# Early first expert units inside the attention tail, with PSUM banks reassigned and the router's steps moved into the expert loop

A Trainium2 kernel in raw Bass, reviewed for correctness before it was run.

## The reference

~~~python
import numpy as np
import jax
import jax.numpy as jnp
def _softmax(x, axis=-1):
    return jax.nn.softmax(x, axis=axis)
def _gelu(x):
    return jax.nn.gelu(x, approximate=True)
def _silu(x):
    return jax.nn.silu(x)
def _sigmoid(x):
    return jax.nn.sigmoid(x)
def _layernorm(x, axis=-1, eps=1e-05):
    m = jnp.mean(x, axis=axis, keepdims=True)
    v = jnp.var(x, axis=axis, keepdims=True)
    return (x - m) / jnp.sqrt(v + eps)
def _scatter_add(tgt, idx, src, axis=0):
    return tgt.at[idx].add(src)
def _segment_sum(src, seg, n):
    return jax.ops.segment_sum(src, seg, n)
kernel_name = 'mk_adaln_d1_jaxref_r8_f0658d'
def setup_inputs(seed: int=0):
    np.random.seed(seed)
    _w = jnp.asarray
    def _L0_attn_setup():
        import jax, jax.numpy as jnp
        import numpy as np
        import math
        DIM = 256
        HEAD_DIM = 128
        NUM_HEADS = DIM // HEAD_DIM
        D_H = HEAD_DIM
        B = 2
        L = 512
        BASE_LR = 0.01
        BASE_LR_INV = BASE_LR + math.log(-math.expm1(-BASE_LR))
        NS_COEFFS = [(4.0848, -6.8946, 2.927), (3.9505, -6.3029, 2.6377), (3.7418, -5.5913, 2.3037), (2.8769, -3.1427, 1.2046), (2.8366, -3.0525, 1.2012)]
        def _silu_backprop(dy, x):
            s = jax.nn.sigmoid(x)
            return dy * s * (1.0 + x * (1.0 - s))
        def _zeropower_ns5(G):
            X = G.astype(jnp.bfloat16)
            transposed = G.shape[1] > G.shape[2]
            if transposed:
                X = jnp.swapaxes(X, 1, 2)
            nrm = jnp.linalg.norm(X.astype(jnp.float32).reshape(X.shape[0], -1), axis=1)
            X = X / (nrm[:, None, None].astype(jnp.bfloat16) + 1e-07)
            for a, b, c in NS_COEFFS:
                A = X @ jnp.swapaxes(X, 1, 2)
                Bm = b * A + c * (A @ A)
                X = a * X + Bm @ X
            if transposed:
                X = jnp.swapaxes(X, 1, 2)
            return X.astype(jnp.float32)
        def _l2_norm(x):
            return x / (jnp.linalg.norm(x, axis=-1, keepdims=True) + 1e-05)
        def _rms_norm(x, w, eps=1e-05):
            return x * jax.lax.rsqrt(jnp.mean(x * x, axis=-1, keepdims=True) + eps) * w
        def _lact_swiglu(w0, w1, w2, q, k, v, lr0, lr1, lr2):
            w0_norm = jnp.linalg.norm(w0, axis=2, keepdims=True)
            w1_norm = jnp.linalg.norm(w1, axis=2, keepdims=True)
            w2_norm = jnp.linalg.norm(w2, axis=2, keepdims=True)
            qT = jnp.swapaxes(q, 1, 2)
            vT = jnp.swapaxes(v, 1, 2)
            kT = jnp.swapaxes(k, 1, 2)
            gate_before_act = w0 @ kT
            hidden_before_mul = w2 @ kT
            silu_gate = jax.nn.silu(gate_before_act)
            hidden = silu_gate * hidden_before_mul
            dhidden = jnp.swapaxes(w1, 1, 2) @ vT
            dhidden_before_mul = dhidden * silu_gate
            dgate = dhidden * hidden_before_mul
            dgate_before_act = _silu_backprop(dgate, gate_before_act)
            dw1 = vT @ (jnp.swapaxes(hidden, 1, 2) * lr1)
            dw0 = dgate_before_act @ (k * lr0)
            dw2 = dhidden_before_mul @ (k * lr2)
            w0 = _zeropower_ns5(dw0)
            w1 = _zeropower_ns5(dw1)
            w2 = _zeropower_ns5(dw2)
            w1 = w1 + dw1
            w0 = w0 + dw0
            w2 = w2 + dw2
            w0 = w0 / (jnp.linalg.norm(w0, axis=2, keepdims=True) + 1e-05) * w0_norm
            w1 = w1 / (jnp.linalg.norm(w1, axis=2, keepdims=True) + 1e-05) * w1_norm
            w2 = w2 / (jnp.linalg.norm(w2, axis=2, keepdims=True) + 1e-05) * w2_norm
            h = w2 @ qT
            g = jax.nn.silu(w0 @ qT)
            o = jnp.swapaxes(w1 @ (g * h), 1, 2)
            return o
        key = jax.random.key(seed)
        ks = jax.random.split(key, 8)
        x = jax.random.normal(ks[0], (B, L, DIM), jnp.float32)
        w_qkv = jax.random.normal(ks[1], (3 * DIM, DIM), jnp.float32) * DIM ** (-0.5)
        w_lr = jax.random.normal(ks[2], (3 * NUM_HEADS, DIM), jnp.float32) * DIM ** (-0.5)
        w_o = jax.random.normal(ks[3], (DIM, DIM), jnp.float32) * DIM ** (-0.5)
        w0 = jax.random.normal(ks[4], (NUM_HEADS, D_H, HEAD_DIM), jnp.float32) / math.sqrt(HEAD_DIM)
        w1 = jax.random.normal(ks[5], (NUM_HEADS, HEAD_DIM, D_H), jnp.float32) / math.sqrt(D_H)
        w2 = jax.random.normal(ks[6], (NUM_HEADS, D_H, HEAD_DIM), jnp.float32) / math.sqrt(HEAD_DIM)
        o_norm_w = jnp.ones((HEAD_DIM,), jnp.float32)
        return {'x': x, 'w_qkv': w_qkv, 'w_lr': w_lr, 'w_o': w_o, 'w0': w0, 'w1': w1, 'w2': w2, 'o_norm_w': o_norm_w}
    _L0_attn_in = _L0_attn_setup()
    def _L0_ffn_setup():
        import jax, jax.numpy as jnp
        import numpy as np
        from jax import lax
        H = 256
        I = 176
        E = 16
        TOP_K = 6
        IS = 2 * I
        def _swiglu(x, w13_, w2_):
            gu = x @ w13_.T
            g, u = jnp.split(gu, 2, axis=-1)
            return jax.nn.silu(g) * u @ w2_.T
        key = jax.random.key(seed)
        ks = jax.random.split(key, 6)
        return {'hidden_states': jax.random.normal(ks[0], (1, 256, H), jnp.float32), 'gate_w': jax.random.normal(ks[1], (E, H), jnp.float32) * 0.02, 'w13': jax.random.normal(ks[2], (E, 2 * I, H), jnp.float32) * 0.02, 'w2': jax.random.normal(ks[3], (E, H, I), jnp.float32) * 0.02, 'sw13': jax.random.normal(ks[4], (2 * IS, H), jnp.float32) * 0.02, 'sw2': jax.random.normal(ks[5], (H, IS), jnp.float32) * 0.02}
    _L0_ffn_in = _L0_ffn_setup()
    _L0_c = _w((lambda *s: np.random.randn(*s).astype(np.float32) * 0.05)(8, 256))
    _L0_wmod = _w((lambda *s: np.random.randn(*s).astype(np.float32) * 0.05)(256, 6 * 256) * 256 ** (-0.5))
    _d = {'L0_attn_x': _L0_attn_in['x'], 'L0_attn_w_qkv': _L0_attn_in['w_qkv'], 'L0_attn_w_lr': _L0_attn_in['w_lr'], 'L0_attn_w_o': _L0_attn_in['w_o'], 'L0_attn_w0': _L0_attn_in['w0'], 'L0_attn_w1': _L0_attn_in['w1'], 'L0_attn_w2': _L0_attn_in['w2'], 'L0_attn_o_norm_w': _L0_attn_in['o_norm_w'], 'L0_ffn_gate_w': _L0_ffn_in['gate_w'], 'L0_ffn_w13': _L0_ffn_in['w13'], 'L0_ffn_w2': _L0_ffn_in['w2'], 'L0_ffn_sw13': _L0_ffn_in['sw13'], 'L0_ffn_sw2': _L0_ffn_in['sw2'], 'L0_c': _L0_c, 'L0_wmod': _L0_wmod}
    _x0 = _d['L0_attn_x']
    _d['L0_attn_x'] = jax.random.normal(jax.random.fold_in(jax.random.key(seed), 1), (8, 256, 256), dtype=_x0.dtype)
    del _x0
    return _d
def reference(L0_attn_x, L0_attn_w_qkv, L0_attn_w_lr, L0_attn_w_o, L0_attn_w0, L0_attn_w1, L0_attn_w2, L0_attn_o_norm_w, L0_ffn_gate_w, L0_ffn_w13, L0_ffn_w2, L0_ffn_sw13, L0_ffn_sw2, L0_c, L0_wmod):
    def _L0_attn_ref(x, w_qkv, w_lr, w_o, w0, w1, w2, o_norm_w):
        import jax, jax.numpy as jnp
        import numpy as np
        import math
        DIM = 256
        HEAD_DIM = 128
        NUM_HEADS = DIM // HEAD_DIM
        D_H = HEAD_DIM
        B = 2
        L = 512
        BASE_LR = 0.01
        BASE_LR_INV = BASE_LR + math.log(-math.expm1(-BASE_LR))
        NS_COEFFS = [(4.0848, -6.8946, 2.927), (3.9505, -6.3029, 2.6377), (3.7418, -5.5913, 2.3037), (2.8769, -3.1427, 1.2046), (2.8366, -3.0525, 1.2012)]
        def _silu_backprop(dy, x):
            s = jax.nn.sigmoid(x)
            return dy * s * (1.0 + x * (1.0 - s))
        def _zeropower_ns5(G):
            X = G.astype(jnp.bfloat16)
            transposed = G.shape[1] > G.shape[2]
            if transposed:
                X = jnp.swapaxes(X, 1, 2)
            nrm = jnp.linalg.norm(X.astype(jnp.float32).reshape(X.shape[0], -1), axis=1)
            X = X / (nrm[:, None, None].astype(jnp.bfloat16) + 1e-07)
            for a, b, c in NS_COEFFS:
                A = X @ jnp.swapaxes(X, 1, 2)
                Bm = b * A + c * (A @ A)
                X = a * X + Bm @ X
            if transposed:
                X = jnp.swapaxes(X, 1, 2)
            return X.astype(jnp.float32)
        def _l2_norm(x):
            return x / (jnp.linalg.norm(x, axis=-1, keepdims=True) + 1e-05)
        def _rms_norm(x, w, eps=1e-05):
            return x * jax.lax.rsqrt(jnp.mean(x * x, axis=-1, keepdims=True) + eps) * w
        def _lact_swiglu(w0, w1, w2, q, k, v, lr0, lr1, lr2):
            w0_norm = jnp.linalg.norm(w0, axis=2, keepdims=True)
            w1_norm = jnp.linalg.norm(w1, axis=2, keepdims=True)
            w2_norm = jnp.linalg.norm(w2, axis=2, keepdims=True)
            qT = jnp.swapaxes(q, 1, 2)
            vT = jnp.swapaxes(v, 1, 2)
            kT = jnp.swapaxes(k, 1, 2)
            gate_before_act = w0 @ kT
            hidden_before_mul = w2 @ kT
            silu_gate = jax.nn.silu(gate_before_act)
            hidden = silu_gate * hidden_before_mul
            dhidden = jnp.swapaxes(w1, 1, 2) @ vT
            dhidden_before_mul = dhidden * silu_gate
            dgate = dhidden * hidden_before_mul
            dgate_before_act = _silu_backprop(dgate, gate_before_act)
            dw1 = vT @ (jnp.swapaxes(hidden, 1, 2) * lr1)
            dw0 = dgate_before_act @ (k * lr0)
            dw2 = dhidden_before_mul @ (k * lr2)
            w0 = _zeropower_ns5(dw0)
            w1 = _zeropower_ns5(dw1)
            w2 = _zeropower_ns5(dw2)
            w1 = w1 + dw1
            w0 = w0 + dw0
            w2 = w2 + dw2
            w0 = w0 / (jnp.linalg.norm(w0, axis=2, keepdims=True) + 1e-05) * w0_norm
            w1 = w1 / (jnp.linalg.norm(w1, axis=2, keepdims=True) + 1e-05) * w1_norm
            w2 = w2 / (jnp.linalg.norm(w2, axis=2, keepdims=True) + 1e-05) * w2_norm
            h = w2 @ qT
            g = jax.nn.silu(w0 @ qT)
            o = jnp.swapaxes(w1 @ (g * h), 1, 2)
            return o
        b, l, d = x.shape
        bh = b * NUM_HEADS
        qkv = jax.nn.silu(x @ w_qkv.T)
        qkv = qkv.reshape(b, l, 3, NUM_HEADS, HEAD_DIM)
        qkv = jnp.transpose(qkv, (2, 0, 3, 1, 4)).reshape(3, bh, l, HEAD_DIM)
        q, k, v = (qkv[0], qkv[1], qkv[2])
        q = _l2_norm(q)
        k = _l2_norm(k)
        lr = jax.nn.softplus(x @ w_lr.T + BASE_LR_INV)
        lr = lr.reshape(b, l, NUM_HEADS, 3, 1)
        lr = jnp.transpose(lr, (3, 0, 2, 1, 4)).reshape(3, bh, l, 1)
        lr0, lr1, lr2 = (lr[0], lr[1], lr[2])
        W0 = jnp.tile(w0, (b, 1, 1))
        W1 = jnp.tile(w1, (b, 1, 1))
        W2 = jnp.tile(w2, (b, 1, 1))
        o = _lact_swiglu(W0, W1, W2, q, k, v, lr0, lr1, lr2)
        o = _rms_norm(o, o_norm_w)
        o = o.reshape(b, NUM_HEADS, l, HEAD_DIM)
        o = jnp.transpose(o, (0, 2, 1, 3)).reshape(b, l, d)
        return o @ w_o.T
    def _L0_ffn_ref(hidden_states, gate_w, w13, w2, sw13, sw2):
        import jax, jax.numpy as jnp
        import numpy as np
        from jax import lax
        H = 256
        I = 176
        E = 16
        TOP_K = 6
        IS = 2 * I
        def _swiglu(x, w13_, w2_):
            gu = x @ w13_.T
            g, u = jnp.split(gu, 2, axis=-1)
            return jax.nn.silu(g) * u @ w2_.T
        B, S, Hd = hidden_states.shape
        x = hidden_states.reshape(-1, Hd)
        T = x.shape[0]
        scores = jax.nn.softmax(x @ gate_w.T, axis=-1)
        topk_w, topk_ids = lax.top_k(scores, TOP_K)
        topk_w = topk_w / (topk_w.sum(-1, keepdims=True) + 1e-20)
        combine = jnp.einsum('tk,tke->te', topk_w, jax.nn.one_hot(topk_ids, E, dtype=topk_w.dtype))
        def body(acc, ew):
            w13_e, w2_e, c_e = ew
            y = _swiglu(x, w13_e, w2_e)
            return (acc + c_e[:, None] * y, None)
        out, _ = lax.scan(body, jnp.zeros_like(x), (w13, w2, combine.T))
        out = out + _swiglu(x, sw13, sw2)
        return out.reshape(B, S, Hd)
    x = L0_attn_x
    mod = (_silu(L0_c) @ L0_wmod).reshape(L0_c.shape[0], 6, 1, -1)
    sa, ca, ga, sb, cb, gb = (mod[:, 0], mod[:, 1], mod[:, 2], mod[:, 3], mod[:, 4], mod[:, 5])
    ga = (2 * (ga >= 0) - 1) * jnp.maximum(jnp.abs(ga), 0.25)
    gb = (2 * (gb >= 0) - 1) * jnp.maximum(jnp.abs(gb), 0.25)
    h = _layernorm(x, axis=-1) * (1 + ca) + sa
    x = x + ga * _L0_attn_ref(h, L0_attn_w_qkv, L0_attn_w_lr, L0_attn_w_o, L0_attn_w0, L0_attn_w1, L0_attn_w2, L0_attn_o_norm_w)
    h = _layernorm(x, axis=-1) * (1 + cb) + sb
    x = x + gb * _L0_ffn_ref(h, L0_ffn_gate_w, L0_ffn_w13, L0_ffn_w2, L0_ffn_sw13, L0_ffn_sw2)
    return x
_drawn_inputs = setup_inputs
def setup_inputs(seed=0):
    import zlib
    import numpy as np
    out = dict(_drawn_inputs(seed))
    spreads = {'L0_attn_o_norm_w': (1.0, 0.2)}
    factors = {'L0_ffn_gate_w': 8.0,
     'L0_ffn_w13': 8.0,
     'L0_ffn_w2': 8.0,
     'L0_ffn_sw13': 8.0,
     'L0_ffn_sw2': 8.0}
    for name, (base, spread) in spreads.items():
        noise = np.random.default_rng([zlib.crc32(name.encode()), seed]).standard_normal(out[name].shape)
        drawn = base * np.exp(spread * noise) if base else spread * noise
        out[name] = jnp.asarray(drawn.astype(out[name].dtype))
    for name, factor in factors.items():
        out[name] = (out[name] * factor).astype(out[name].dtype)
    return out
~~~

## The kernel before

This version passed the check below.

Parts that the change does not touch are left out, as marked.

~~~python
import math
import struct
from contextlib import ExitStack
import concourse.bass as bass
from concourse import mybir
F32 = mybir.dt.float32
F32R = mybir.dt.float32r
BF16 = mybir.dt.bfloat16
ALU = mybir.AluOpType
ACT = mybir.ActivationFunctionType
AX = mybir.AxisListType
P = 128
B, L, D = 8, 256, 256
T = B * L
NT = T // P
TPB = L // P
BLK = 512
NBLK = T // BLK
KC = D // P
NH, HD = 2, 128
QKV = 3 * D
NLR = 3 * NH
NMAT = B * NH * 3
MPG = BLK // P
NGRP = NMAT // MPG
E, I, TOPK = 16, 176, 6
IS = 2 * I
ROWS = E * I + IS
CH = -(-ROWS // P)
CPG = 5
NWG = CH // CPG
COMBINE_AT = (2, 7)
LAG = 3
SHARED = -(-IS // P)
assert SHARED * P + E * I == CH * P
WCOLS = KC * 2 * P + D
LN_EPS = 1e-5
L2_EPS = 1e-5
BASE_LR = 0.01
BASE_LR_INV = BASE_LR + math.log(-math.expm1(-BASE_LR))
NS_COEFFS = [(4.0848, -6.8946, 2.927), (3.9505, -6.3029, 2.6377), (3.7418, -5.5913, 2.3037),
             (2.8769, -3.1427, 1.2046), (2.8366, -3.0525, 1.2012)]
NS_STEPS = len(NS_COEFFS)
SA, CA, GA, SB_, CB, GB = range(6)
LG0 = BLK // 4
def as_bf16(v):
    bits = struct.unpack("<I", struct.pack("<f", v))[0]
    bits = (bits + 0x7FFF + ((bits >> 16) & 1)) & 0xFFFF0000
    return struct.unpack("<f", struct.pack("<I", bits))[0]
NS = [tuple(as_bf16(v) for v in abc) for abc in NS_COEFFS]
def build(nc, x_d, c_d, wmod_d, qkvw_d, w02_d, w1_d, wnat_d, wo_d, onw_d, gate_d, ident_d, moew_d, comb_d, out_d):
    ctx = ExitStack()
    with ctx:
        def sem(name):
            return ctx.enter_context(nc.semaphore(name))
        top = [(nc.sbuf_base + 63) // 64 * 64]
        def region(nbytes):
            at = top[0]
            top[0] = at + (nbytes + 63) // 64 * 64
            assert top[0] <= nc.sbuf_usable_end, top[0] - nc.sbuf_usable_end
            return at
        def at(name, shape, dt, offset):
            return nc.alloc_sbuf_tensor_at(name, shape, dt, offset=offset)
        def sb(name, shape, dt):
            n = 1
            for s in shape[1:]:
                n *= s
            return at(name, shape, dt, region(n * (2 if dt == BF16 else 4)))
        K16 = T * 2 * 4
        R_x = region(K16)
# ... lines 71 to 79 left out
        R_wo = region(B * NH * D * 4)
        assert R_k == R_q + K16 and R_vT == R_kT + K16
        x = at("x", [P, NT, D], F32, R_x)
        qk = at("qk", [P, 2 * NH, NT, P], F32, R_q)
# ... lines 84 to 88 left out
        X = at("X", [P, NMAT, P], BF16, R_q)
        WT = at("WT", [P, NMAT, P], F32, R_kT)
        h2T = at("h2T", [P, KC, T], F32, R_qT)
        x1T = at("x1T", [P, KC, T], F32, R_x1T)
        h2hi = at("h2hi", [P, KC, T], F32R, R_x1T + K16)
        assert R_x1T + 2 * K16 == R_dw + NMAT * P * 4
        h2lo = at("h2lo", [P, KC, T], F32R, R_q)
        wog = at("wog", [P, B, NH, D], F32, R_wo)
        whi = [at("whi0", [P, CPG, WCOLS], F32R, R_k), at("whi1", [P, CPG, WCOLS], F32R, R_wo)]
        wlo = [at("wlo0", [P, CPG, WCOLS], F32R, R_v), at("wlo1", [P, CPG, WCOLS], F32R, R_x)]
        def carve(start, names):
            made, where = [], start
# ... lines 101 to 187 left out
        banks = [ctx.enter_context(nc.psum_tensor(f"ps{i}", [P, 2 * BLK], F32)) for i in range(4)]
        def bank(i):
            return banks[i // 2][:, (i % 2) * BLK:(i % 2 + 1) * BLK]
        S = {n: sem(n) for n in (
            "ld_xa", "ld_xb", "ld_xc", "ld_mod", "ld_mod2", "ld_id", "ld_qkv", "ld_c", "ld_wn", "ld_w", "ld_raw0", "ld_raw1", "st_out",
# ... lines 193 to 200 left out
            "gh_ps", "g_ok", "gh_ok", "o_ps", "o_ok", "osq_ok", "oss_ps", "oss_v", "rr_ok", "y_ps", "x1a", "x1_ok",
            "x1t_ps", "x1t_ok", "stat2", "agg2", "var2", "rs2_ok", "xn2_ok", "tr2_ps", "h2_ok", "hi_ok", "lo_ok",
            "lg_ps", "rt", "rt_sub", "rt_ex", "cmb_ok", "cmb_ps", "combT_ok", "st_comb", "ld_cw0", "ld_cw1", "ld_cw2",
            "w_hi", "w_prep", "e_up", "e_sg", "e_a", "e_p", "e_hi", "e_lo", "e_dn", "y_acc")}
        block = ctx.enter_context(nc.Block())
        def bc(ap, n):
            return ap.to_broadcast(list(ap.shape[:-1]) + [n])
        def gate_ps(i):
            return up_bank(i)[:, :, 0, :]
        def hid_ps(i):
            return up_bank(i)[:, :, 1, :]
        def up_bank(i):
            return banks[i][:, :].rearrange("p (m g d) -> p m g d", m=4, g=2)
        def dh_ps(i):
            return bank(4 + i).rearrange("p (m d) -> p m d", d=P)
        def xt_ps(m):
            return bank(6 + m % 2).bitcast(BF16)[:, 0:BLK].rearrange("p (a d) -> p a d", d=P)
        FIRST_T = [4, 5, 2, 3, 6, 7, 4, 5, 6, 7, 6, 7]
        def first_xt_ps(g):
            return bank(FIRST_T[g]).bitcast(BF16)[:, 0:BLK].rearrange("p (a d) -> p a d", d=P)
        def frob_ps(b):
            return bank(7)[:, 3 * P:3 * P + 6] if b < B - 2 else bank(3)[:, 0:6]
        NU = NWG * NBLK * CPG
        def unit(n):
            wg, blk, c = n // (NBLK * CPG), n // CPG % NBLK, n % CPG
            return wg, blk, c, slice(blk * BLK, (blk + 1) * BLK)
        def is_shared(n):
            return unit(n)[0] * CPG + unit(n)[2] < SHARED
        routed = [n for n in range(NU) if not is_shared(n)]
        turn = {n: k for k, n in enumerate(routed)}
        pieces = []
        for n in routed:
            r0 = (unit(n)[0] * CPG + unit(n)[2] - SHARED) * P
            experts = range(r0 // I, (r0 + P - 1) // I + 1)
            pieces.append([(e, max(0, e * I - r0), min(P, (e + 1) * I - r0)) for e in experts])
        loads = [sum(len(pieces[i]) for i in range(k % 3, k + 1, 3)) for k in range(len(routed))]
        def gate_bank(n):
            return bank(n % 3)
        def lin_bank(n):
            return bank(3 + n % 3)
        def comb_ps(half, i):
            n = COMBINE_AT[half] + 1
            return (gate_bank(n), lin_bank(n))[i][0:E, :]
        @block.sync
        def _(sp):
            sp.dma_start(cT[:, :, :], c_d).then_inc(S["ld_c"], 16)
            sp.dma_start(x[:, 0:4, :], x_d[:, 0:4, :]).then_inc(S["ld_xa"], 16)
            sp.dma_start(x[:, 4:8, :], x_d[:, 4:8, :]).then_inc(S["ld_xb"], 16)
            sp.dma_start(x[:, 8:, :], x_d[:, 8:, :]).then_inc(S["ld_xc"], 16)
            sp.dma_start(w02[:, :, :], w02_d).then_inc(S["ld_w"], 16)
            sp.dma_start(w1s[:, :, :], w1_d).then_inc(S["ld_w"], 16)
            sp.dma_start(gatew[:, :, :], gate_d).then_inc(S["ld_w"], 16)
            sp.wait_ge(S["dw_ps"], B)
            def weights(j):
                if j >= 2:
                    sp.wait_ge(S["w_prep"], j - 1)
                sp.dma_start(raw[:, j % 2, :], moew_d[:, j, :]).then_inc(S[f"ld_raw{j % 2}"], 16)
            for j in range(CPG):
                weights(j)
            for n in range(NU):
                wg, blk, c, tok = unit(n)
                for half in range(2):
                    if n == (0, 8)[half]:
                        sp.wait_ge(S["combT_ok"], 2 * (half + 1))
                        cols = slice(half * T // 2, (half + 1) * T // 2)
                        sp.dma_start(comb_d[:, cols], combT[:, cols]).then_inc(S["st_comb"], 16)
                        sp.wait_ge(S["st_comb"], 16 * (half + 1))
                if n in turn:
                    k = turn[n]
                    if k >= 3:
                        sp.wait_ge(S["e_p"], routed[k - 3] + 1)
                    else:
                        sp.wait_ge(S["y_ps"], NT)
                    for e, p0, p1 in pieces[k]:
                        sp.dma_start(cw[p0:p1, k % 3, :], comb_d[e, tok].partition_broadcast(p1 - p0)).then_inc(S[f"ld_cw{k % 3}"], 16)
                step = n % (NBLK * CPG) - 4
                if step >= 0 and step % 2 == 0 and step // 2 < CPG and wg + 1 < NWG:
                    weights((wg + 1) * CPG + step // 2)
            for i in range(NBLK):
                sp.wait_ge(S["y_acc"], 2 * KC * ((NWG - 1) * NBLK + i + 1))
                sp.dma_start(out_d[:, :, i * BLK:(i + 1) * BLK], x1T[:, :, i * BLK:(i + 1) * BLK]).then_inc(S["st_out"], 16)
            sp.wait_ge(S["st_out"], 16 * NBLK)
        @block.gpsimd
        def _(po):
# ... lines 285 to 296 left out
            for b in range(4):
                if b < 3:
                    inverse_deviation(b)
                h1_low(b)
            for blk in range(NBLK):
                tiles = slice(blk * 4, blk * 4 + 4)
                po.wait_ge(S["ss_ok"], 4 * (blk + 1))
                exps = half[:, 0:NH * 4].rearrange("p (a t) -> p a t", a=NH)
# ... lines 305 to 318 left out
            def frobenius(b):
                m = slice(6 * b, 6 * b + 6)
                po.wait_ge(S["f_sum"], b + 1)
                po.tensor_tensor(fnb[:, m], fsum[:, m], half[:, 0:6], ALU.pow).then_inc(S["f_norm"], 1)
# ... lines 323 to 347 left out
            def split_weights(j):
                wg, c = divmod(j, CPG)
                if c == 0:
# ... lines 351 to 356 left out
                    else:
                        po.wait_ge(S["e_dn"], (wg - 1) * NBLK * CPG)
                po.wait_ge(S[f"ld_raw{j % 2}"], 16 * (j // 2 + 1))
                po.tensor_copy(whi[wg % 2][:, c, :], raw[:, j % 2, :]).then_inc(S["w_hi"], 1)
                po.wait_ge(S["w_hi"], j + 1)
                po.tensor_tensor(wlo[wg % 2][:, c, :], raw[:, j % 2, :], whi[wg % 2][:, c, :].bitcast(F32),
                                 ALU.subtract).then_inc(S["w_prep"], 1)
            for j in range(CPG):
                split_weights(j)
# ... lines 366 to 393 left out
        def _(ac):
# ... lines 395 to 412 left out
            def turned_out(blk, kind):
                for h in range(NH):
                    n = blk * 6 + kind * NH + h
                    ac.wait_ge(S["at_ps"], n + 1)
                    dst = (vT, kT)[kind]
                    ac.activation(dst[:, h, blk * BLK:(blk + 1) * BLK], bank(2 + n % 2), ACT.Copy).then_inc(S["at_sb_a"], 1)
            def sigmoid(b):
                i = b % 2
# ... lines 421 to 428 left out
            for t in range(NT + 5):
# ... lines 430 to 441 left out
                if t == NT + 4:
                    for h in range(NH):
                        n = (NBLK - 1) * 6 + 2 * NH + h
                        ac.wait_ge(S["at_ps"], n + 1)
                        ac.activation(qT[:, h, (NBLK - 1) * BLK:], bank(2 + n % 2), ACT.Copy).then_inc(S["at_sb_v"], 1)
                if t == 3:
                    ac.wait_ge(S["ld_wn"], 48)
# ... lines 449 to 518 left out
            def row_squares(b):
                ac.wait_ge(S["w_ok"], (6 * b + 5) // MPG + 1)
                for m in range(6 * b, 6 * b + 6):
                    if m:
                        ac.wait_ge(S["rss_ok"], m)
                    ac.activation(junk[:, :], dw[:, m, :], ACT.Square, bias=zero[:, :], accum_out=rows[:, m:m + 1]).then_inc(S["rss_ok"], 1)
            def exponentials(half):
                tiles = slice(half * (NT // 2), (half + 1) * (NT // 2))
                ac.wait_ge(S["rt_sub"], half + 1)
                ac.activation(ex[:, tiles, :], ex[:, tiles, :], ACT.Exp, bias=zero[:, :]).then_inc(S["rt_ex"], 1)
            def combine_out(half):
                ac.wait_ge(S["cmb_ps"], half + 1)
                for i in range(2):
                    blk = 2 * half + i
                    ac.activation(combT[:, blk * BLK:(blk + 1) * BLK], comb_ps(half, i), ACT.Copy).then_inc(S["combT_ok"], 1)
            def gate_out(b):
                ac.wait_ge(S["gh_ps"], b + 1)
# ... lines 536 to 546 left out
            for s in range(B + 1):
# ... lines 548 to 555 left out
                    ac.activation(osq[:, b % 2, :, :], oT[:, b % 2, :, :], ACT.Square, bias=zero[:, :]).then_inc(S["osq_ok"], 1)
                if s + 1 < B:
                    gate_out(s + 1)
                if s == B - 2:
                    exponentials(0)
                b = s - 1
                if b >= 0:
                    tok = slice(b * L, (b + 1) * L)
                    ac.wait_ge(S["mod_sb"], 7)
                    ac.wait_ge(S["tr2_ps"], b + 1)
                    for c in range(KC):
                        ac.activation(h2T[:, c, tok], bank(1)[:, c * L:(c + 1) * L], ACT.Identity,
                                      scale=modc[:, CB, c, b:b + 1], bias=modc[:, SB_, c, b:b + 1]).then_inc(S["h2_ok"], 1)
                    ac.wait_ge(S["h2_ok"], KC * (b + 1))
                    ac.wait_ge(S["rss_ok"], min(NMAT, 6 * (b + 6)))
                    ac.activation(h2hi[:, :, tok], h2T[:, :, tok], ACT.Copy).then_inc(S["hi_ok"], 1)
                for b in {0: (4, 5), 1: (6,), 2: (7,)}.get(s, ()):
                    row_squares(b)
            exponentials(1)
            def high(n):
                ac.wait_ge(S["e_p"], n + 1)
                if n >= 4:
                    ac.wait_ge(S["e_dn"], n - 3)
                ac.activation(ahi[:, n % 4, :], pm[:, n % 3, :], ACT.Copy).then_inc(S["e_hi"], 1)
            for n in range(NU):
                if n in COMBINE_AT:
                    combine_out(COMBINE_AT.index(n))
                ac.wait_ge(S["e_up"], n + 1)
                if n >= 2:
                    ac.wait_ge(S["e_p"], n - 1)
                ac.activation(sgm[:, n % 2, :], gate_bank(n), ACT.Silu, bias=zero[:, :]).then_inc(S["e_sg"], 1)
                if n >= 1:
                    high(n - 1)
            high(NU - 1)
        @block.tensor
        def _(pe_):
            mm = pe_.matmul
            def modulation(js):
                for j in js:
                    for c in range(KC):
                        for kc in range(KC):
                            last = mm(bank(3)[:, (j * KC + c) * B:(j * KC + c + 1) * B],
                                      wmod[:, kc, j * D + c * P:j * D + (c + 1) * P], scT[:, kc, :], start=(kc == 0), stop=(kc == KC - 1))
                last.then_inc(S["mod_ps"], 1)
            def xn_turned(b):
                pe_.wait_ge(S["xn_ok"], TPB * (b + 1))
# ... lines 602 to 607 left out
            def gate_spread(b):
# ... lines 609 to 612 left out
                else:
                    pe_.wait_ge(S["gb_done"], b - 1)
                mm(bank(2 + b % 2)[:, 0:D], ohot[:, b, :], garow[:, :], start=True, stop=True).then_inc(S["gb_ps"], 1)
            def turned(blk, kind):
                if kind == 0:
# ... lines 618 to 620 left out
                for h in range(NH):
                    n = blk * 6 + kind * NH + h
                    if kind == 0 and blk == 0:
                        pe_.wait_ge(S["gb_done"], B)
                    elif kind == 0:
# ... lines 626 to 633 left out
            def fast_up(b):
# ... lines 635 to 640 left out
                elif b == 1:
                    pe_.wait_ge(S["at_sb_v"], NH * NBLK)
                    pe_.wait_ge(S["at_sb_a"], 2 * NH * NBLK)
                else:
                    pe_.wait_ge(S["b_dg"], b - 1)
                for tl in range(TPB):
                    for h in range(NH):
                        tok = (b * TPB + tl) * P
                        mm(up_bank(i)[:, tl * NH + h, :, :], kT[:, h, tok:tok + P],
                           w02[:, h, :].rearrange("p (g d) -> p g d", g=2), start=True, stop=True)
                        last = mm(dh_ps(i)[:, tl * NH + h, :], vT[:, h, tok:tok + P], w1s[:, h, :], start=True, stop=True)
                last.then_inc(S["up_ps"], 1)
            pe_.wait_ge(S["silu_c"], 1)
# ... lines 654 to 703 left out
            def frob_sums(b):
                pe_.wait_ge(S["f_ss"], 6 * (b + 1))
                mm(frob_ps(b), ones[:, :], fss[:, 6 * b:6 * b + 6], start=True, stop=True).then_inc(S["f_ps"], 1)
            def first_turn(g):
                pe_.wait_ge(S["x_init"], (4 * g + 3) // 6 + 1)
# ... lines 709 to 733 left out
            NR = NGRP * NS_STEPS
            for r in range(NR + 4):
                n = r
                if n < NR:
# ... lines 738 to 744 left out
                    for a in range(MPG):
                        XTm = XT[:, g * MPG + a, :]
                        last = mm(bank(n % 2)[:, a * P:(a + 1) * P], XTm, XTm, start=True, stop=True)
                    last.then_inc(S["a_ps"], 1)
                n = r - 1
                if r in (1, 2, 3):
                    first_turn(8 + r)
                if 0 <= n < NR:
# ... lines 753 to 757 left out
                    for a in range(MPG):
                        Am = Ar[:, n % 2, a * P:(a + 1) * P]
                        last = mm(bank(2 + n % 2)[:, a * P:(a + 1) * P], Am, Am, start=True, stop=True)
                    last.then_inc(S["b_ps"], 1)
                n = r - 2
                if 0 <= n < NR:
# ... lines 764 to 767 left out
                    for a in range(MPG):
                        o = bank(4 + n % 2)[:, a * P:(a + 1) * P]
                        Xm = X[:, g * MPG + a, :]
                        mm(o, aI[:, n // NGRP, :], Xm, start=True, stop=False)
                        last = mm(o, Br[:, n % 2, a * P:(a + 1) * P], Xm, start=False, stop=True)
                    last.then_inc(S["x_ps"], 1)
                n = r - 3
# ... lines 775 to 793 left out
                        last = pe_.transpose(bank(6 + g % 2)[:, a * P:(a + 1) * P], dw[:, g * MPG + a, :], ident[:, :])
                    last.then_inc(S["wt_ps"], 1)
            pe_.wait_ge(S["x_sb"], NR)
            pe_.wait_ge(S["wt_sb"], NGRP)
            def gate_hidden(b):
                if b >= 1:
                    pe_.wait_ge(S["gh_ok"], NH * b)
                for h in range(NH):
                    for o, j in ((bank(2), 0), (bank(3), 2)):
                        last = mm(o[:, h * L:(h + 1) * L], WT[:, b * 6 + 3 * h + j, :], qT[:, h, b * L:(b + 1) * L], start=True, stop=True)
                last.then_inc(S["gh_ps"], 1)
            def outputs(b):
                pe_.wait_ge(S["gh_ok"], NH * (b + 1))
                if b >= 1:
                    pe_.wait_ge(S["o_ok"], NH * b)
                for h in range(NH):
                    last = mm(bank(4)[:, h * L:(h + 1) * L], WT[:, b * 6 + 3 * h + 1, :], gh[:, b % 2, h, :], start=True, stop=True)
                last.then_inc(S["o_ps"], 1)
            gate_hidden(0)
            outputs(0)
            for s in range(B + 2):
                if s + 1 < B:
                    gate_hidden(s + 1)
                b = s
                if b < B:
                    pe_.wait_ge(S["osq_ok"], b + 1)
                    if b >= 1:
                        pe_.wait_ge(S["oss_v"], b)
                    for tl in range(TPB):
                        for h in range(NH):
                            col = (b * TPB + tl) * NH + h
                            last = mm(bank(7)[:, col:col + 1], osq[:, b % 2, h, tl * P:(tl + 1) * P], ones[:, 0:1], start=True, stop=True)
                    last.then_inc(S["oss_ps"], 1)
                b = s - 1
                if 0 <= b < B:
                    pe_.wait_ge(S["xn2_ok"], TPB * (b + 1))
                    if b >= 1:
                        pe_.wait_ge(S["h2_ok"], KC * b)
                    for c in range(KC):
                        for tl in range(TPB):
# ... lines 834 to 836 left out
                if b < B:
                    pe_.wait_ge(S["o_ok"], NH * (b + 1))
                    for tl in range(TPB):
# ... lines 840 to 842 left out
                        for h in range(NH):
                            last = mm(bank(5 * tl)[:, h * D:(h + 1) * D], oT[:, b % 2, h, tl * P:(tl + 1) * P], wog[:, b, h, :], start=True, stop=True)
                        last.then_inc(S["y_ps"], 1)
                if s + 1 < B:
                    outputs(s + 1)
                b = s - 2
                if b >= 0:
                    pe_.wait_ge(S["h2_ok"], KC * (b + 1))
                    pe_.wait_ge(S["oss_v"], min(s + 1, B))
                    for t in range(b * TPB, (b + 1) * TPB):
                        for c in range(KC):
                            last = mm(bank(7)[:, LG0 + t * E:LG0 + (t + 1) * E], h2T[:, c, t * P:(t + 1) * P], gatew[:, c, :], start=(c == 0), stop=(c == KC - 1))
                    last.then_inc(S["lg_ps"], 1)
                b = s
                if b < B:
                    pe_.wait_ge(S["x1_ok"], TPB * (b + 1))
                    if b >= 1:
                        pe_.wait_ge(S["x1t_ok"], b)
                    for c in range(KC):
                        for tl in range(TPB):
                            last = pe_.transpose(bank(6)[:, c * L + tl * P:c * L + (tl + 1) * P], x[:, b * TPB + tl, c * P:(c + 1) * P], ident[:, :])
                    last.then_inc(S["x1t_ps"], 1)
            pe_.wait_ge(S["x1t_ok"], B)
            def up(n):
                wg, blk, c, tok = unit(n)
                if blk == 0:
                    pe_.wait_ge(S["w_prep"], wg * CPG + c + 1)
                if wg == 0 and c == 0:
                    pe_.wait_ge(S["lo_ok"], BLK // L * (blk + 1))
                if n >= 3:
                    pe_.wait_ge(S["e_p"], n - 2)
                for part, o in enumerate((gate_bank(n), lin_bank(n))):
                    for kc in range(KC):
                        cols = slice(kc * 2 * P + part * P, kc * 2 * P + (part + 1) * P)
                        hi, lo = whi[wg % 2][:, c, cols], wlo[wg % 2][:, c, cols]
                        for k, (w_, a_) in enumerate(((hi, h2hi), (lo, h2hi), (hi, h2lo))):
                            last = mm(o, w_, a_[:, kc, tok], start=(kc == 0 and k == 0), stop=(kc == KC - 1 and k == 2))
                last.then_inc(S["e_up"], 1)
            def down(n):
                wg, blk, c, tok = unit(n)
                pe_.wait_ge(S["e_lo"], n + 1)
                if c == 0 and n:
                    pe_.wait_ge(S["y_acc"], 2 * KC * (n // CPG))
                for f in range(KC):
                    cols = slice(KC * 2 * P + f * P, KC * 2 * P + (f + 1) * P)
                    hi, lo = whi[wg % 2][:, c, cols], wlo[wg % 2][:, c, cols]
                    for k, (w_, a_) in enumerate(((hi, ahi[:, n % 4, :]), (lo, ahi[:, n % 4, :]), (hi, alo[:, n % 3, :]))):
                        last = mm(bank(6 + f), w_, a_, start=(c == 0 and k == 0), stop=(c == CPG - 1 and k == 2))
                last.then_inc(S["e_dn"], 1)
            def combine_turned(half):
                pe_.wait_ge(S["cmb_ok"], half + 1)
                n = COMBINE_AT[half] + 1
                if n >= 3:
                    pe_.wait_ge(S["e_p"], n - 2)
                for i in range(2):
                    for a in range(4):
                        last = pe_.transpose(comb_ps(half, i)[:, a * P:(a + 1) * P], cmb[:, half * (NT // 2) + 4 * i + a, :], ident[:, :])
                last.then_inc(S["cmb_ps"], 1)
            for n in range(NU + LAG):
                if n < NU:
                    if n in COMBINE_AT:
                        combine_turned(COMBINE_AT.index(n))
                    if n - 1 in COMBINE_AT:
                        pe_.wait_ge(S["combT_ok"], 2 * (COMBINE_AT.index(n - 1) + 1))
                    up(n)
                if n >= LAG:
                    down(n - LAG)
        @block.vector
        def _(ve):
            ve.memset(zero[:, :], 0.0).then_inc(S["const"], 1)
            ve.memset(eps[:, :], LN_EPS).then_inc(S["const"], 1)
            ve.memset(ones[:, :], 1.0).then_inc(S["const"], 1)
            ve.memset(half[:, :], 0.5).then_inc(S["const"], 1)
            ve.memset(mhalf[:, :], -0.5).then_inc(S["const"], 1)
            ve.memset(mone[:, :], -1.0).then_inc(S["const"], 1)
            def stats(blk):
                for t in range(blk * 4, blk * 4 + 4):
                    ve.bn_stats(st[:, t, :], x[:, t, :]).then_inc(S["stat1"], 1)
                for t in range(blk * 4, blk * 4 + 4):
                    ve.wait_ge(S["stat1"], t + 1)
                    ve.bn_aggr(mv[:, t, :], st[:, t, :]).then_inc(S["agg1"], 1)
                ve.wait_ge(S["agg1"], 4 * (blk + 1))
                ve.tensor_scalar(var2[:, blk * 4:blk * 4 + 4], mv[:, blk * 4:blk * 4 + 4, 1], LN_EPS, None, ALU.add).then_inc(S["var1"], 1)
# ... lines 926 to 943 left out
            def q_out(blk):
                for h in range(NH):
                    n = blk * 6 + 2 * NH + h
                    ve.wait_ge(S["at_ps"], n + 1)
                    ve.tensor_copy(qT[:, h, blk * BLK:(blk + 1) * BLK], bank(2 + n % 2)).then_inc(S["at_sb_v"], 1)
            def scale_k(blk):
                tiles = slice(blk * 4, blk * 4 + 4)
                for i, (part, ready) in enumerate(((slice(NH, 2 * NH), "nrm_k"), (slice(0, NH), "nrm_q"))):
                    n = 2 * blk + i + 1
                    ve.wait_ge(S[ready], blk + 1)
                    ve.tensor_scalar(qkn[:, part, tiles], qkn[:, part, tiles], L2_EPS, None, ALU.add).then_inc(S["nrm_e"], 1)
                    ve.wait_ge(S["nrm_e"], n)
                    ve.reciprocal(rn[:, part, tiles], qkn[:, part, tiles]).then_inc(S["nrm_ok"], 1)
                    if i == 0:
                        ve.wait_ge(S["nrm_ok"], n)
# ... lines 959 to 976 left out
            for t in range(NT):
                blk, i = divmod(t, 4)
                if t % TPB == 0 and t // TPB + 2 < B:
                    normalise(t // TPB + 2)
                ve.wait_ge(S["qk_sb"], t + 1)
# ... lines 982 to 1085 left out
            NR = NGRP * NS_STEPS
# ... lines 1087 to 1113 left out
            def col(ap, tiles):
                return bc(ap[:, tiles].rearrange("p (t o) -> p t o", o=1), E)
            def route_scores(half):
                tiles = slice(half * (NT // 2), (half + 1) * (NT // 2))
                lg = bank(7)[:, LG0:LG0 + NT * E].rearrange("p (t e) -> p t e", e=E)[:, tiles, :]
# ... lines 1119 to 1121 left out
            def route_probs(half):
# ... lines 1123 to 1127 left out
                rstep(ve.tensor_tensor(pe[:, tiles, 0:E], ex[:, tiles, :], col(sm, tiles), ALU.mult))
            def route_top(half):
                tiles = slice(half * (NT // 2), (half + 1) * (NT // 2))
                for t in range(tiles.start, tiles.stop):
                    ins = ve.max(top8[:, t, :], pe[:, t, 0:E])
# ... lines 1133 to 1137 left out
                rstep(ve.tensor_scalar(msk[:, tiles, :], rep[:, tiles, 0:E], -1.0, None, ALU.is_equal))
            def route_combine(half):
                tiles = slice(half * (NT // 2), (half + 1) * (NT // 2))
                rstep(ve.tensor_tensor(cmb[:, tiles, :], pe[:, tiles, 0:E], msk[:, tiles, :], ALU.mult))
                rstep(ve.tensor_reduce(sm[:, tiles], cmb[:, tiles, :], AX.X, ALU.add))
                rstep(ve.tensor_scalar(sm[:, tiles], sm[:, tiles], 1e-20, None, ALU.add))
                rstep(ve.reciprocal(mx[:, tiles], sm[:, tiles]))
                ve.tensor_tensor(cmb[:, tiles, :], cmb[:, tiles, :], col(mx, tiles), ALU.mult).then_inc(S["cmb_ok"], 1)
            def low_part(b):
                tok = slice(b * L, (b + 1) * L)
                ve.wait_ge(S["hi_ok"], b + 1)
                ve.tensor_tensor(h2lo[:, :, tok], h2T[:, :, tok], h2hi[:, :, tok].bitcast(F32), ALU.subtract).then_inc(S["lo_ok"], 1)
            def gate_hidden(b):
                ve.wait_ge(S["w_scale"], b + 1)
# ... lines 1152 to 1158 left out
            for s in range(B + 1):
# ... lines 1160 to 1177 left out
                if b < B:
                    cols = slice(4 * b, 4 * b + 4)
                    ve.wait_ge(S["oss_ps"], b + 1)
                    if s == B - 2:
                        route_scores(0)
                    ve.tensor_scalar(oss[:, cols], bank(7)[:, cols], 1.0 / HD, LN_EPS, ALU.mult, ALU.add).then_inc(S["oss_v"], 1)
                if s + 1 < B:
                    gate_hidden(s + 1)
                if s >= 2:
                    low_part(s - 2)
                if b < B:
                    ve.wait_ge(S["rr_ok"], b + 1)
                    tiles = range(b * TPB, (b + 1) * TPB)
                    for h, done in enumerate(("x1a", "x1_ok")):
                        for t in tiles:
                            ve.wait_ge(S["y_ps"] if h == 0 else S["x1a"], t + 1)
                            ve.scalar_tensor_tensor(out=x[:, t, :], in0=bank(5 * (t % TPB))[:, h * D:(h + 1) * D], scalar=rr[:, t * NH + h:t * NH + h + 1],
                                                    in1=x[:, t, :], op0=ALU.mult, op1=ALU.add).then_inc(S[done], 1)
                    for t in tiles:
                        ve.wait_ge(S["x1_ok"], t + 1)
                        ve.bn_stats(st[:, t, :], x[:, t, :]).then_inc(S["stat2"], 1)
                    for t in tiles:
                        ve.wait_ge(S["stat2"], t + 1)
                        ve.bn_aggr(mv[:, t, :], st[:, t, :]).then_inc(S["agg2"], 1)
                    ve.wait_ge(S["agg2"], TPB * (b + 1))
                    ve.tensor_scalar(var2[:, b * TPB:(b + 1) * TPB], mv[:, b * TPB:(b + 1) * TPB, 1], LN_EPS, None, ALU.add).then_inc(S["var2"], 1)
            route_top(0)
            route_combine(0)
            low_part(B - 1)
            def low(n):
                ve.wait_ge(S["e_hi"], n + 1)
                if n >= 3:
                    ve.wait_ge(S["e_dn"], n - 2)
                ve.tensor_tensor(alo[:, n % 3, :], pm[:, n % 3, :], ahi[:, n % 4, :].bitcast(F32), ALU.subtract).then_inc(S["e_lo"], 1)
            def add_y(q):
                blk = q % NBLK
                ve.wait_ge(S["e_dn"], (q + 1) * CPG)
                for c in range(KC):
                    for i in range(BLK // L):
                        b = blk * (BLK // L) + i
                        y = x1T[:, c, b * L:(b + 1) * L]
                        ve.scalar_tensor_tensor(out=y, in0=bank(6 + c)[:, i * L:(i + 1) * L], scalar=modc[:, GB, c, b:b + 1], in1=y,
                                                op0=ALU.mult, op1=ALU.add).then_inc(S["y_acc"], 1)
            ve.wait_ge(S["x1t_ok"], B)
            route_scores(1)
            for n in range(NU + LAG):
                if n == 1:
                    route_probs(1)
                if n == 2:
                    route_top(1)
                if n == 4:
                    route_combine(1)
                routed_n = n < NU and not is_shared(n)
                if n < NU:
                    ve.wait_ge(S["e_sg"], n + 1)
                    if n >= 3:
                        ve.wait_ge(S["e_lo"], n - 2)
                if routed_n:
                    ve.wait_ge(S["e_p"], max(n - 1, 1))
                    ve.tensor_tensor(am[:, n % 2, :], sgm[:, n % 2, :], lin_bank(n), ALU.mult).then_inc(S["e_a"], 1)
                elif n < NU:
                    ve.tensor_tensor(pm[:, n % 3, :], sgm[:, n % 2, :], lin_bank(n), ALU.mult).then_inc(S["e_p"], 1)
                if n >= LAG and (n - LAG) % CPG == CPG - 1:
                    add_y((n - LAG) // CPG)
                if routed_n:
                    k = turn[n]
                    ve.wait_ge(S["e_a"], k + 1)
                    ve.wait_ge(S[f"ld_cw{k % 3}"], 16 * loads[k])
                    ve.tensor_tensor(pm[:, n % 3, :], am[:, n % 2, :], cw[:, k % 3, :], ALU.mult).then_inc(S["e_p"], 1)
                if 1 <= n <= NU:
                    low(n - 1)
def kernel(**inputs):
# ... lines 1250 to 1253 left out
    def parts(m, n):
        return np.ascontiguousarray(m.reshape(n, m.shape[0] // n, *m.shape[1:]).swapaxes(0, 1))
    w0, w1, w2 = a["L0_attn_w0"], a["L0_attn_w1"], a["L0_attn_w2"]
    wnat = np.stack([m[h] for h in range(NH) for m in (w0, w1, w2)], 1)
# ... lines 1258 to 1281 left out
    args = [nc.dram_tensor(f"in_{k}", v.shape, mybir.dt.from_np(v.dtype), kind="ExternalInput").ap() for k, v in arrays.items()]
    out = nc.dram_tensor("out_0", (P, KC, T), F32, kind="ExternalOutput").ap()
    comb = nc.dram_tensor("combine", (E, T), F32).ap()
    build(nc, *args, comb, out)
    r = run_bass_kernel_spmd(nc, [{f"in_{k}": v for k, v in arrays.items()}], core_ids=[0])
    got = np.asarray(r.results[0]["out_0"])
    return np.ascontiguousarray(got.transpose(2, 1, 0).reshape(B, L, D))
~~~

## The change

The change starts the mixture-of-experts work sooner. The tensor engine issues the up-projections of the first two units while the attention tail is still draining, into PSUM banks that the tail has already released. To clear the vector and scalar engines before the first unit, the remaining router steps, the last low-part split and the second exponential move into the opening trips of the expert loop. The combine transposes and the second combine store are moved later to match.

~~~diff
--- before.py
+++ after.py
@@ -28,9 +28,10 @@
 ROWS = E * I + IS
 CH = -(-ROWS // P)
 CPG = 5
 NWG = CH // CPG
-COMBINE_AT = (2, 7)
+EARLY = 2
+COMBINE_AT = (3, 8)
 LAG = 3
 SHARED = -(-IS // P)
 assert SHARED * P + E * I == CH * P
 WCOLS = KC * 2 * P + D
@@ -234,11 +235,11 @@
             experts = range(r0 // I, (r0 + P - 1) // I + 1)
             pieces.append([(e, max(0, e * I - r0), min(P, (e + 1) * I - r0)) for e in experts])
         loads = [sum(len(pieces[i]) for i in range(k % 3, k + 1, 3)) for k in range(len(routed))]
         def gate_bank(n):
-            return bank(n % 3)
+            return bank((2, 4, 0)[n % 3])
         def lin_bank(n):
-            return bank(3 + n % 3)
+            return bank((3, 5, 1)[n % 3])
         def comb_ps(half, i):
             n = COMBINE_AT[half] + 1
             return (gate_bank(n), lin_bank(n))[i][0:E, :]
         @block.sync
@@ -259,9 +260,9 @@
                 weights(j)
             for n in range(NU):
                 wg, blk, c, tok = unit(n)
                 for half in range(2):
-                    if n == (0, 8)[half]:
+                    if n == half * (NBLK // 2) * CPG:
                         sp.wait_ge(S["combT_ok"], 2 * (half + 1))
                         cols = slice(half * T // 2, (half + 1) * T // 2)
                         sp.dma_start(comb_d[:, cols], combT[:, cols]).then_inc(S["st_comb"], 16)
                         sp.wait_ge(S["st_comb"], 16 * (half + 1))
@@ -570,17 +571,18 @@
                     ac.wait_ge(S["rss_ok"], min(NMAT, 6 * (b + 6)))
                     ac.activation(h2hi[:, :, tok], h2T[:, :, tok], ACT.Copy).then_inc(S["hi_ok"], 1)
                 for b in {0: (4, 5), 1: (6,), 2: (7,)}.get(s, ()):
                     row_squares(b)
-            exponentials(1)
             def high(n):
                 ac.wait_ge(S["e_p"], n + 1)
                 if n >= 4:
                     ac.wait_ge(S["e_dn"], n - 3)
                 ac.activation(ahi[:, n % 4, :], pm[:, n % 3, :], ACT.Copy).then_inc(S["e_hi"], 1)
             for n in range(NU):
                 if n in COMBINE_AT:
                     combine_out(COMBINE_AT.index(n))
+                if n == COMBINE_AT[0] + 1:
+                    exponentials(1)
                 ac.wait_ge(S["e_up"], n + 1)
                 if n >= 2:
                     ac.wait_ge(S["e_p"], n - 1)
                 ac.activation(sgm[:, n % 2, :], gate_bank(n), ACT.Silu, bias=zero[:, :]).then_inc(S["e_sg"], 1)
@@ -808,11 +810,28 @@
                     pe_.wait_ge(S["o_ok"], NH * b)
                 for h in range(NH):
                     last = mm(bank(4)[:, h * L:(h + 1) * L], WT[:, b * 6 + 3 * h + 1, :], gh[:, b % 2, h, :], start=True, stop=True)
                 last.then_inc(S["o_ps"], 1)
+            def up(n):
+                wg, blk, c, tok = unit(n)
+                if blk == 0:
+                    pe_.wait_ge(S["w_prep"], wg * CPG + c + 1)
+                if wg == 0 and c == 0:
+                    pe_.wait_ge(S["lo_ok"], BLK // L * (blk + 1))
+                if n >= 3:
+                    pe_.wait_ge(S["e_p"], n - 2)
+                for part, o in enumerate((gate_bank(n), lin_bank(n))):
+                    for kc in range(KC):
+                        cols = slice(kc * 2 * P + part * P, kc * 2 * P + (part + 1) * P)
+                        hi, lo = whi[wg % 2][:, c, cols], wlo[wg % 2][:, c, cols]
+                        for k, (w_, a_) in enumerate(((hi, h2hi), (lo, h2hi), (hi, h2lo))):
+                            last = mm(o, w_, a_[:, kc, tok], start=(kc == 0 and k == 0), stop=(kc == KC - 1 and k == 2))
+                last.then_inc(S["e_up"], 1)
             gate_hidden(0)
             outputs(0)
             for s in range(B + 2):
+                if s >= B - 1 and s - (B - 1) < EARLY:
+                    up(s - (B - 1))
                 if s + 1 < B:
                     gate_hidden(s + 1)
                 b = s
                 if b < B:
@@ -862,23 +881,8 @@
                         for tl in range(TPB):
                             last = pe_.transpose(bank(6)[:, c * L + tl * P:c * L + (tl + 1) * P], x[:, b * TPB + tl, c * P:(c + 1) * P], ident[:, :])
                     last.then_inc(S["x1t_ps"], 1)
             pe_.wait_ge(S["x1t_ok"], B)
-            def up(n):
-                wg, blk, c, tok = unit(n)
-                if blk == 0:
-                    pe_.wait_ge(S["w_prep"], wg * CPG + c + 1)
-                if wg == 0 and c == 0:
-                    pe_.wait_ge(S["lo_ok"], BLK // L * (blk + 1))
-                if n >= 3:
-                    pe_.wait_ge(S["e_p"], n - 2)
-                for part, o in enumerate((gate_bank(n), lin_bank(n))):
-                    for kc in range(KC):
-                        cols = slice(kc * 2 * P + part * P, kc * 2 * P + (part + 1) * P)
-                        hi, lo = whi[wg % 2][:, c, cols], wlo[wg % 2][:, c, cols]
-                        for k, (w_, a_) in enumerate(((hi, h2hi), (lo, h2hi), (hi, h2lo))):
-                            last = mm(o, w_, a_[:, kc, tok], start=(kc == 0 and k == 0), stop=(kc == KC - 1 and k == 2))
-                last.then_inc(S["e_up"], 1)
             def down(n):
                 wg, blk, c, tok = unit(n)
                 pe_.wait_ge(S["e_lo"], n + 1)
                 if c == 0 and n:
@@ -903,9 +907,10 @@
                     if n in COMBINE_AT:
                         combine_turned(COMBINE_AT.index(n))
                     if n - 1 in COMBINE_AT:
                         pe_.wait_ge(S["combT_ok"], 2 * (COMBINE_AT.index(n - 1) + 1))
-                    up(n)
+                    if n >= EARLY:
+                        up(n)
                 if n >= LAG:
                     down(n - LAG)
         @block.vector
         def _(ve):
@@ -1200,11 +1205,8 @@
                         ve.wait_ge(S["stat2"], t + 1)
                         ve.bn_aggr(mv[:, t, :], st[:, t, :]).then_inc(S["agg2"], 1)
                     ve.wait_ge(S["agg2"], TPB * (b + 1))
                     ve.tensor_scalar(var2[:, b * TPB:(b + 1) * TPB], mv[:, b * TPB:(b + 1) * TPB, 1], LN_EPS, None, ALU.add).then_inc(S["var2"], 1)
-            route_top(0)
-            route_combine(0)
-            low_part(B - 1)
             def low(n):
                 ve.wait_ge(S["e_hi"], n + 1)
                 if n >= 3:
                     ve.wait_ge(S["e_dn"], n - 2)
@@ -1218,15 +1220,21 @@
                         y = x1T[:, c, b * L:(b + 1) * L]
                         ve.scalar_tensor_tensor(out=y, in0=bank(6 + c)[:, i * L:(i + 1) * L], scalar=modc[:, GB, c, b:b + 1], in1=y,
                                                 op0=ALU.mult, op1=ALU.add).then_inc(S["y_acc"], 1)
             ve.wait_ge(S["x1t_ok"], B)
-            route_scores(1)
             for n in range(NU + LAG):
                 if n == 1:
+                    route_top(0)
+                if n == 2:
+                    route_combine(0)
+                if n == 3:
+                    low_part(B - 1)
+                    route_scores(1)
+                if n == 4:
                     route_probs(1)
-                if n == 2:
+                if n == 5:
                     route_top(1)
-                if n == 4:
+                if n == 6:
                     route_combine(1)
                 routed_n = n < NU and not is_shared(n)
                 if n < NU:
                     ve.wait_ge(S["e_sg"], n + 1)
~~~

## The check

The check is the build for the chip, then a run in the instruction-level simulator with its race detector on. The run must end, and the outputs must be finite and agree with the reference within bounds. The ways it can end:

A. it passes
B. a data race: two accesses to the same memory (SBUF, PSUM or DRAM) that nothing orders, a PSUM bank conflict among them
C. a semaphore race: a wait that different increments can meet, or an increment or clear that is not ordered with a wait and can change what the wait sees
D. deadlock or hang: instructions wait on each other for ever, whether the build finds the cycle, the simulator stops, or the run times out
E. NaN or inf turns up in an output or on the way
F. wrong values: finite, but they differ from the reference by more than the check allows
G. a read of memory that was never written or still holds another tile's data, or an access out of bounds
H. the build refuses the kernel: no space, an operand or instruction that the hardware rules do not allow, or a check of the builder such as low-precision accumulation
I. the chip stops the program with an error

## The review, before the run

**Early `up` and its banks.** The new map `(2, 4, 0)` / `(3, 5, 1)` gives unit 0 banks 2 and 3, unit 1 banks 4 and 5, and unit 2 banks 0 and 1.
- `up(0)` runs at s=7. Banks 2 and 3 were last filled by `gate_hidden(7)`, and `outputs(7)` at s=6 already waited for `gh_ok` >= 16. Safe.
- `up(1)` runs at s=8. Bank 4 is freed by `o_ok` >= 16 and bank 5 by `x1_ok` >= 16, both waited for at s=7. Safe.
- `up(2)` runs after the tail. Bank 1 is freed by `h2_ok` >= 16 at s=9, and bank 0 by `x1_ok`. Safe.
- The operands of `up(0)` need `lo_ok` >= 2, which `low_part(0)` and `low_part(1)` give at vector s=2 and 3. `w_prep` >= 1 and 2 come from a GpSimd loop that appears to precede its tail work. No cycle found.

**Combine banks.** Half 0 borrows unit 4's banks (4, 5) after `e_p` >= 2. Half 1 borrows unit 9's banks (2, 3) after `e_p` >= 7. Each wait covers the previous user, unit 1 or unit 6. `up(4)` and `up(9)` wait for `combT_ok` 2 and 4. Safe.

**Combine store.** Half 1 is now stored at n=10. Its first reader is routed unit 13 (blk 2), and units 8 and 9 are blk 1, so they read half 0. Safe.

**Deadlock.** Vector n=2 gives `cmb_ok` 1. PE n=3 then turns it, scalar n=3 copies it out, sync stores it and loads `cw`, and vector n=3 uses it. For half 1, `route_scores(1)` is at vector n=3, `exponentials(1)` at scalar n=4, and `route_combine(1)` at vector n=6, before PE n=8 needs it. Between the tensor, scalar and vector engines no chain points forwards in trip number. `up(15)` needs `lo_ok` >= 8, reached at vector n=3.

**Bank 7, the least trusted place.** The router logits of all 16 tiles sit in `bank(7)[:, LG0:LG0 + NT * E]`, columns 128 to 383. `route_scores(1)` reads the half for tiles 8 to 15, columns 256 to 383. The down-projection writes `bank(6 + f)`, so f=1 covers all 512 columns of bank 7, and its first matmul has `start=True`.

Before the change, `route_scores(1)` stood ahead of the vector loop. `down(0)` waits for `e_lo` >= 1, which `low(0)` posts at vector trip n=1, so that wait also covered the logits read. Now `route_scores(1)` is under `if n == 3`, two trips after the increment that releases `down(0)`.

These are all the waits PE passes on trip n=3, up to the bank 7 write:
- `combine_turned(0)`: `cmb_ok` >= 1 (start of vector n=2) and `e_p` >= 2 (vector n=1).
- `up(3)`: `w_prep` >= 4 and `e_p` >= 1. There is no `lo_ok` wait, since c=3.
- `down(0)`: `e_lo` >= 1 (vector n=1). The `y_acc` wait is skipped by `c == 0 and n`.

The latest vector instruction PE is known to follow is the end of `route_combine(0)`. After it the vector engine still does unit 2's product, `low(1)`, `low_part(7)` and only then the logits read. In the other direction, `route_scores(1)` follows the logits matmuls but has no tie to `down(0)`.

A PE write and a VectorE read of the same PSUM bytes are therefore unordered. The Trainium skill's PSUM page says such same-bank, same-quadrant accesses are not arbitrated and must be guarded by a semaphore. The eight transposes and twelve matmuls ahead of `down(0)` may let the read win in practice, but that is timing and not order. If the write won, the logits of half the tokens would be overwritten.

**Rest.** `e_p`, `e_up`, `e_sg` and `lo_ok` each keep one producer and the same totals. Router slices by half are disjoint. The numerics are unchanged. Scratch aliasing in the omitted carve lines cannot be fully closed, notably for the later `low_part(7)` read of `h2T`.

Chances: A 6%, B 86%, C 1%, D 3%, E 0.5%, F 2%, G 1%, H 0.3%, I 0.2%.

Forecast: B.

## The result

The version failed with a data race.

~~~text
PsumBankConflict: PSUM bank conflict (core 0): PE WRITE(ps3) and the earlier DVE READ(ps3) both use PSUM bank 7, partitions 0-31, and nothing orders them: the earlier instruction is DVE instruction #551 and engine PE is only synchronized with DVE instructions through #547. Two engines may not access one 2048-byte PSUM bank within the same 32-partition quadrant at the same time, reads included and whether or not their bytes overlap (here partitions 0-127 on DVE and 0-127 on PE): the bank is one single-ported RAM per partition and the hardware does not arbitrate. On trn2 the NEFF runs to completion and NRT reports TRAINIUM_NC_ERROR_TYPE_PSUM_COLLISION (NRT_EXEC_COMPLETED_WITH_ERR, code 1004), a colliding read can return corrupted data and a colliding Activation or DVE write is mostly dropped; measured for every pairing of a PE write, an Activation read or write and a DVE read or write in one block, clean across quadrants and across banks. Order the two with a semaphore wait, or put them on different banks. (neuron-cc's scheduler fences such pairs, in a pass concourse does not run; Tile serializes the accesses to each PSUM bank.)
Prior Instruction I-8368 : DVE TensorReduce wait:S[lg_ps]>=8 out=[dt.float32@mx_162_set+8:[[16, 128], [1, 8]]] in=[dt.float32@ps3_set+768:[[1024, 128], [16, 8], [1, 16]]] op=AluOpType.max axis=AxisListType.X  update:S[rt]++1
Current Instruction I-5234 :  PE Matmult out=[dt.float32@ps3_set+512:[[1024, 128], [1, 512]]] in=[dt.float32r@ahi_113_set:[[2048, 128], [1, 512]], dt.float32r@whi0_63_set+640:[[3840, 128], [1, 128]]] start_tensor_calc=True stop_tensor_calc=False tile_size=(128, 128) tile_position=(0, 0) 
~~~

## The repair

A later version passed the same check. Against the failing version:

~~~diff
--- before.py
+++ after.py
@@ -881,18 +881,20 @@
                         for tl in range(TPB):
                             last = pe_.transpose(bank(6)[:, c * L + tl * P:c * L + (tl + 1) * P], x[:, b * TPB + tl, c * P:(c + 1) * P], ident[:, :])
                     last.then_inc(S["x1t_ps"], 1)
             pe_.wait_ge(S["x1t_ok"], B)
             def down(n):
                 wg, blk, c, tok = unit(n)
                 pe_.wait_ge(S["e_lo"], n + 1)
                 if c == 0 and n:
                     pe_.wait_ge(S["y_acc"], 2 * KC * (n // CPG))
+                if n == 0:
+                    pe_.wait_ge(S["rt_sub"], 2)
                 for f in range(KC):
                     cols = slice(KC * 2 * P + f * P, KC * 2 * P + (f + 1) * P)
                     hi, lo = whi[wg % 2][:, c, cols], wlo[wg % 2][:, c, cols]
                     for k, (w_, a_) in enumerate(((hi, ahi[:, n % 4, :]), (lo, ahi[:, n % 4, :]), (hi, alo[:, n % 3, :]))):
                         last = mm(bank(6 + f), w_, a_, start=(c == 0 and k == 0), stop=(c == CPG - 1 and k == 2))
                 last.then_inc(S["e_dn"], 1)
             def combine_turned(half):
                 pe_.wait_ge(S["cmb_ok"], half + 1)
                 n = COMBINE_AT[half] + 1
@@ -1220,21 +1222,21 @@
                         y = x1T[:, c, b * L:(b + 1) * L]
                         ve.scalar_tensor_tensor(out=y, in0=bank(6 + c)[:, i * L:(i + 1) * L], scalar=modc[:, GB, c, b:b + 1], in1=y,
                                                 op0=ALU.mult, op1=ALU.add).then_inc(S["y_acc"], 1)
             ve.wait_ge(S["x1t_ok"], B)
             for n in range(NU + LAG):
                 if n == 1:
                     route_top(0)
                 if n == 2:
                     route_combine(0)
+                    route_scores(1)
                 if n == 3:
                     low_part(B - 1)
-                    route_scores(1)
                 if n == 4:
                     route_probs(1)
                 if n == 5:
                     route_top(1)
                 if n == 6:
                     route_combine(1)
                 routed_n = n < NU and not is_shared(n)
                 if n < NU:
                     ve.wait_ge(S["e_sg"], n + 1)
~~~

## Which parts matter

Each of these was run through the same check:

- only the part of the repair at lines 890 to 890 (from `for f in range(KC):`) of the failing version: passed the check
- only the part of the repair at lines 1229 to 1231 (from `if n == 3:`) of the failing version: failed with a data race, as before

## Why

**The lines.** The fault comes from moving `route_scores(1)` from in front of the vector engine's unit loop to its trip n=3, under `if n == 3:`. Nothing was added to `down` to match.

**The shared bank.** The router logits lie in `bank(7)[:, LG0:LG0 + NT * E]`, with LG0 = 128 and E = 16. The second half, tiles 8 to 15, starts at column 128 + 8·16 = 256 of bank 7. Bank 7 begins at element 512 of `ps3`, so the read starts at 768. The message prints `ps3_set+768`, eight tiles of 16, and `wait:S[lg_ps]>=8`. That is the max reduction of `route_scores(1)`.

The PE write is `ps3_set+512` with 512 columns, which is all of bank 7. Its weights start at `whi0` + 640 = KC·2·P + P, so f=1 and c=0. `ahi` is at slot 0 and the start flag is set. In weight group 0 the units with c=0 are 0, 5, 10 and 15, and only 0 has n % 4 = 0. The earliest unit that fits is therefore 0, issued by `down(0)` on PE trip n=3.

**What PE knows by then.** `down(0)` waits for `e_lo` >= 1, posted by `low(0)` on vector trip 1. `up(3)` waits for `w_prep` >= 4 and `e_p` >= 1. `combine_turned(0)` waits for `e_p` >= 2 and `cmb_ok` >= 1. The latest of these on the vector engine is `cmb_ok`, the last instruction of `route_combine(0)`.

After it the vector engine issues four instructions, counting each wait with the instruction it precedes:
- the product of unit 2, which is shared (SHARED = 3);
- `low(1)`;
- `low_part(7)`;
- the logits reduction.

That fits the message: PE is synchronized through #547, and the read is #551. In the old version `route_scores(1)` stood before `low(0)` in vector order, so `e_lo` >= 1 covered it.

**The repair.** This wait in `down` is the cure:

`if n == 0:` / `pe_.wait_ge(S["rt_sub"], 2)`

`exponentials(half)` waits for `rt_sub` at `half + 1`, so the count rises once per half, and 2 means the second half's scores have been formed. PE cannot issue a down-projection write to bank 7 until then. Later `down` calls follow in PE order, so one wait is enough. The run with this part alone passed. It is a real order between the read and the write, not a silenced check.

It closes no cycle either. In code order, `route_scores(1)` on vector trip 3 needs `e_sg` >= 3, hence `up(2)`, and `lg_ps` >= 8. PE issues both before `down(0)`.

Moving `route_scores(1)` to trip 2 does not cure the race, and alone it failed with a data race as before. It still stands after `route_combine(0)`, whose last instruction is the latest one PE has a wait for. Its likely use is to bring `rt_sub` forward so that PE stalls less; no timing is shown.

The new bank map, the early `up` calls and the later combine store have no part in the reported conflict. The passing run keeps all of them.

**Not settled.** The rest of the body of `route_scores` is left out, so how many reads of bank 7 it makes, and which instruction posts `rt_sub`, are unseen. The message of the partial run that failed is not printed.

## On a chip

Yes, if the two accesses met in time: the Trainium skill's PSUM page says a TensorE write and a VectorE read of one bank and quadrant are not arbitrated, raise `PSUM_COLLISION` (status 1004), and mostly give the reader wrong data. If the matmul came wholly first, the logits of half the tokens would be overwritten, which follows from the code. Whether they would meet in a given run is not shown.

## The review in hindsight

The review forecast B and named the exact pair: the f=1 matmul of `down(0)` against the logits read of `route_scores(1)` in bank 7.

The deciding step was to list every wait PE passes on trip n=3 up to the bank 7 write, and to find the latest point they cover in the vector engine's program order. It concluded: "The latest vector instruction PE is known to follow is the end of `route_combine(0)`." It then named the three instructions between that point and the read. The tool's #547 and #551 agree with that count.

It also explained why the old order was safe: the `e_lo` wait covered the logits read while `route_scores(1)` stood ahead of the loop, and does not cover it on trip 3. It declined to accept the transposes and matmuls ahead of `down(0)` as an order. The simulated run saw the read first and still reported the conflict, so that distinction mattered. Its bank and count checks on the early `up` calls agree with the repaired version, which keeps those lines and passes.

## What to carry to other kernels

When a read of PSUM is moved later in one engine's stream, find the next writer of the same bank and list the waits that writer actually passes. A wait made for another value may have covered the read only through program order, and it stops covering it once the read passes the increment. Moving the read a little earlier does not help unless it lands before an increment the writer waits for, directly or through another engine; here, of the two parts of the repair run alone, the one that passed was the wait on the reader's own progress.
